# A change to a kernel

A Trainium2 kernel in Tile. Each change is traced through the code before it is run; then its result is given, and at the end why.

## The inputs

From the reference program:

~~~python
kernel_name = 'mk_sandwich_d1_jaxref_r4_d23767'
_drawn_inputs = setup_inputs
def setup_inputs(seed: int=0):
    np.random.seed(seed)
    _w = jnp.asarray
    def _L0_attn_setup():
        import jax, jax.numpy as jnp
        import numpy as np
        def log_g(x):
            return jnp.where(x >= 0, jnp.log(jax.nn.relu(x) + 0.5), -jax.nn.softplus(-x))
        key = jax.random.key(seed)
        k1, k2, k3 = jax.random.split(key, 3)
        B, S, D = (4, 1024, 512)
        D_INNER = int(D * 1.5)
        x = jax.random.normal(k1, (B, S, D), dtype=jnp.float32)
        w_hg = jax.random.normal(k2, (D, 2 * D_INNER), dtype=jnp.float32) * D ** (-0.5)
        w_out = jax.random.normal(k3, (D_INNER, D), dtype=jnp.float32) * D_INNER ** (-0.5)
        return {'x': x, 'w_hg': w_hg, 'w_out': w_out}
    _L0_attn_in = _L0_attn_setup()
    def _L0_ffn_setup():
        import jax, jax.numpy as jnp
        import numpy as np
        NUM_EXPERTS = 8
        TOP_K = 2
        EMB = 512
        MLP = 1024
        B, S = (4, 256)
        key = jax.random.key(seed)
        ks = jax.random.split(key, 5)
        scale_x = 1.0
        return {'x': jax.random.normal(ks[0], (B, S, EMB), dtype=jnp.float32), 'gate_kernel': jax.random.normal(ks[1], (EMB, NUM_EXPERTS), dtype=jnp.float32) / np.sqrt(EMB), 'w0_kernel': jax.random.normal(ks[2], (NUM_EXPERTS, EMB, MLP), dtype=jnp.float32) / np.sqrt(EMB), 'w1_kernel': jax.random.normal(ks[3], (NUM_EXPERTS, EMB, MLP), dtype=jnp.float32) / np.sqrt(EMB), 'wo_kernel': jax.random.normal(ks[4], (NUM_EXPERTS, MLP, EMB), dtype=jnp.float32) / np.sqrt(MLP)}
    _L0_ffn_in = _L0_ffn_setup()
    _d = {'L0_attn_x': _L0_attn_in['x'], 'L0_attn_w_hg': _L0_attn_in['w_hg'], 'L0_attn_w_out': _L0_attn_in['w_out'], 'L0_ffn_gate_kernel': _L0_ffn_in['gate_kernel'], 'L0_ffn_w0_kernel': _L0_ffn_in['w0_kernel'], 'L0_ffn_w1_kernel': _L0_ffn_in['w1_kernel'], 'L0_ffn_wo_kernel': _L0_ffn_in['wo_kernel']}
    _x0 = _d['L0_attn_x']
    _d['L0_attn_x'] = jax.random.normal(jax.random.fold_in(jax.random.key(seed), 1), (2, 1024, 512), dtype=_x0.dtype)
    del _x0
    return _d
def setup_inputs(seed=0):
    import zlib
    import numpy as np
    out = dict(_drawn_inputs(seed))
    spreads = {}
    factors = {}
    for name, (base, spread) in spreads.items():
        noise = np.random.default_rng([zlib.crc32(name.encode()), seed]).standard_normal(out[name].shape)
        drawn = base * np.exp(spread * noise) if base else spread * noise
        out[name] = jnp.asarray(drawn.astype(out[name].dtype))
    for name, factor in factors.items():
        out[name] = (out[name] * factor).astype(out[name].dtype)
    return out
~~~

## The kernel

This version passes the check below.

~~~python
import concourse.bass as bass
from concourse import mybir
from concourse._compat import with_exitstack
from concourse.bass import ts
F32 = mybir.dt.float32
I32 = mybir.dt.int32
U32 = mybir.dt.uint32
AF = mybir.ActivationFunctionType
ALU = mybir.AluOpType
AX = mybir.AxisListType
ET = mybir.EngineType
P = 128
EPS = 1e-5
class Op:
    __slots__ = (
        "eng", "call", "deps", "ns", "item", "lane", "count", "needed", "tick", "prio", "at", "done", "known",
        "waits", "left", "users", "batch", "load", "quiet", "columns", "follows",
    )
class Program:
    ENGINES = {"PE": "tensor", "ACT": "scalar", "DVE": "vector", "POOL": "gpsimd", "SP": "sync"}
    def __init__(self, nc):
        self.nc = nc
        self.ops = []
        self.places = {}
        self.log = {}
        self.lanes = {}
        self.item = None
    def sbuf(self, name, shape, at, dtype=F32):
        t = self.nc.alloc_sbuf_tensor_at(name, list(shape), dtype, offset=at).ap()
        size = 4
        for s in shape[1:]:
            size *= s
        self.places[t.tensor.name] = ("sbuf", at, size)
        return t
    def bank(self, name, i):
        t = self.nc.alloc_psum_tensor(name, [P, 512], F32).ap()
        self.places[t.tensor.name] = ("psum", i * 2048, 2048)
        return t
    def region(self, x):
        if not hasattr(x, "tensor"):
            return (x, 0, 1, 0, 1)
        space, at, size = self.places[x.tensor.name]
        per = size // 4
        dims = list(x.ap)
        p0, lo = divmod(x.offset, per)
        span = 1 + sum(step * (n - 1) for step, n in dims[1:])
        return (space, p0, p0 + dims[0][1], at + 4 * lo, at + 4 * (lo + span))
    def add(self, eng, call, reads, writes, ns, lane=None, batch=None, load=0, quiet=False, columns=0, after=(), follows=()):
        o = Op()
        o.eng, o.call, o.ns, o.lane, o.batch, o.load = eng, call, ns, lane, batch, load
        o.item = self.item if eng == "PE" else None
        o.columns = columns
        o.quiet = quiet
        o.prio, o.needed, o.tick, o.count = len(self.ops), False, None, None
        o.deps = {d.prio: d for d in after}
        o.follows = follows
        for x, is_write in [(x, False) for x in reads] + [(x, True) for x in writes]:
            r = self.region(x)
            kept = []
            for a in self.log.setdefault(r[0], []):
                ra, wa, oa = a
                if (is_write or wa) and ra[1] < r[2] and r[1] < ra[2] and ra[3] < r[4] and r[3] < ra[4]:
                    if oa is not o:
                        o.deps[oa.prio] = oa
                    if is_write and r[1] <= ra[1] and ra[2] <= r[2] and r[3] <= ra[3] and ra[4] <= r[4]:
                        continue
                if eng == "PE" and oa.eng == "PE" and r == ra and is_write == wa:
                    continue
                kept.append(a)
            kept.append((r, is_write, o))
            self.log[r[0]] = kept
        if lane is not None:
            state = self.lanes.setdefault(lane, [None, 0, None, []])
            if batch is None or state[2] != batch:
                for d in state[3]:
                    o.deps[d.prio] = d
                state[2], state[3] = batch, []
            state[1] += 1
            state[3].append(o)
            o.batch = state[3]
        self.ops.append(o)
        return o
    def __getattr__(self, eng):
        if eng not in self.ENGINES:
            raise AttributeError(eng)
        return Recorder(self, eng)
    def schedule(self):
        ops = self.ops
        for o in ops:
            for d in list(o.deps.values()):
                if d.lane is not None and d.batch is not o.batch:
                    o.deps.update((x.prio, x) for x in d.batch)
            assert all(p < o.prio for p in o.deps)
        for o in ops:
            o.left, o.users, o.at = len(o.deps) + len(o.follows), [], None
        for o in ops:
            for d in [*o.deps.values(), *o.follows]:
                d.users.append(o)
        ready = {e: [] for e in self.ENGINES}
        free = {e: 0.0 for e in self.ENGINES}
        inside = {e: None for e in self.ENGINES}
        queue = {e: [o for o in ops if o.eng == e] for e in self.ENGINES}
        head = {e: 0 for e in self.ENGINES}
        order = {e: [] for e in self.ENGINES}
        dma_free, total = 0.0, 0
        def release(o):
            o.at = max([d.done for d in o.deps.values()], default=0.0)
            ready[o.eng].append(o)
        for o in ops:
            if not o.left:
                release(o)
        while total < len(ops):
            best = None
            for e, rs in ready.items():
                if e == "PE":
                    if head[e] == len(queue[e]):
                        continue
                    c = queue[e][head[e]]
                    if c.at is None:
                        continue
                    c = (max(free[e], c.at), c.prio, c)
                else:
                    c = min(((max(free[e], r.at), r.prio, r) for r in rs), default=None, key=lambda c: c[:2])
                    if c is None:
                        continue
                if best is None or c[:2] < best[:2]:
                    best = c
            start, _, o = best
            e = o.eng
            ready[e].remove(o)
            head[e] += 1
            free[e] = start + o.ns
            if o.lane is None:
                o.done = start + o.ns + 60
            else:
                dma_free = max(dma_free, start) + o.load
                o.done = dma_free + 2000
            order[e].append(o)
            total += 1
            for u in o.users:
                u.left -= 1
                if not u.left:
                    release(u)
        return order
    def place(self, order):
        streams = self.ops
        position = {}
        for e, os_ in order.items():
            for i, o in enumerate(os_):
                position[o.prio] = i
        heads, sequence = {e: 0 for e in order}, []
        seen = set()
        while len(sequence) < len(streams):
            moved = False
            for e, os_ in order.items():
                while heads[e] < len(os_) and all(d in seen for d in os_[heads[e]].deps):
                    o = os_[heads[e]]
                    seen.add(o.prio)
                    sequence.append(o)
                    heads[e] += 1
                    moved = True
            assert moved, "the streams wait for each other"
        lane_counts = {}
        for o in streams:
            if o.lane is not None:
                lane_counts[o.lane] = lane_counts.get(o.lane, 0) + 16
                o.count = lane_counts[o.lane]
        last = {e: {} for e in order}
        for o in sequence:
            known = dict(last[o.eng])
            o.waits = {}
            for d in sorted(o.deps.values(), key=lambda d: -d.prio):
                if d.lane is not None:
                    key, value, tell = ("dma", d.lane), max(x.count for x in d.batch), d.batch
                elif d.eng == o.eng and (d.eng == "PE" or d.quiet):
                    continue
                else:
                    key, value, tell = ("eng", d.eng), position[d.prio], [d]
                if known.get(key, -1) >= value:
                    continue
                o.waits[key] = value
                if d.lane is None:
                    d.needed = True
                for x in tell:
                    for k, v in x.known.items():
                        known[k] = max(known.get(k, -1), v)
                known[key] = value
            last[o.eng] = known
            o.known = dict(known)
            if o.lane is None:
                o.known[("eng", o.eng)] = max(o.known.get(("eng", o.eng), -1), position[o.prio])
        for os_ in order.values():
            count = 0
            for o in os_:
                if o.lane is None:
                    count += o.needed
                    o.count = count
    def emit(self):
        nc = self.nc
        order = self.schedule()
        self.place(order)
        sems = {e: nc.alloc_semaphore(f"s_{e}") for e in order}
        for i, lane in enumerate(self.lanes):
            self.lanes[lane][0] = nc.alloc_semaphore(f"d_{i}")
        def waits(o):
            for (kind, name), value in o.waits.items():
                if kind == "dma":
                    yield self.lanes[name][0], value
                else:
                    yield sems[name], order[name][value].count
        def one(eng, o, *args):
            for s, v in waits(o):
                eng.wait_ge(s, v)
            i = o.call(eng, *args[: o.columns])
            if o.lane is not None:
                i.then_inc(self.lanes[o.lane][0], 16)
            elif o.needed:
                i.then_inc(sems[o.eng], 1)
        for e, os_ in order.items():
            eng = getattr(nc, self.ENGINES[e])
            i = 0
            while i < len(os_):
                item = os_[i].item
                if item is None:
                    one(eng, os_[i])
                    i += 1
                    continue
                k = i
                while k < len(os_) and os_[k].item is item:
                    k += 1
                for arm in eng.Switch(item.values["PE"], len(item.sizes), hint=item.label):
                    for o in os_[i:k]:
                        one(eng, o, item.sizes[arm])
                i = k
        for lane, (s, n, _, _) in self.lanes.items():
            nc.sync.wait_ge(s, 16 * n)
class Recorder:
    def __init__(self, program, eng):
        self.program, self.eng = program, eng
    def __getattr__(self, name):
        program, eng = self.program, self.eng
        def record(*args, ns=None, **kw):
            aps = [a for a in (*args, *kw.values()) if hasattr(a, "tensor")]
            out, ins = aps[0], aps[1:]
            if name == "matmul" and not kw["start"]:
                ins = [*ins, out]
            size = 1
            for s in (aps[1] if name == "bn_stats" else out).shape[1:]:
                size *= s
            if ns is None:
                ns = {"PE": 20 + 1.68 * size, "ACT": 180 + 0.83 * size, "DVE": 120 + 1.1 * size}.get(eng, 200 + 2 * size)
                if name == "tensor_tensor_scan":
                    ns = 180 + 2.1 * size
            return program.add(eng, lambda e: getattr(e, name)(*args, **kw), ins, [out], ns)
        return record
class Item:
    def __init__(self, slot, sizes):
        self.slot, self.sizes, self.values, self.label = slot, sizes, {}, f"item{slot}"
def mingru_then_moe(nc, x, w_hg, w_out, w_gate, w0, w1, wo, out):
    B, S, D = x.shape
    DI = w_out.shape[0]
    E = w_gate.shape[1]
    M = w0.shape[2]
    T = B * S
    CH = 512
    NB = T // CH
    BPS = S // CH
    NT = CH // P
    TT = T // P
    KD = D // P
    KE = DI // P
    KM = M // P
    W = 512
    REG = T + W
    STEP = 32
    NS = W // STEP
    LEAST_A = 2 * (T - CH) // E
    LEAST_Z = 2 * CH // E
    NR = (2 * T - LEAST_A - LEAST_Z + E * (W - 1)) // W
    NI = NR + 2
    MORE = NR - (2 * T - 2 * W) // W
    NQ = 4
    A = W // 32
    g = Program(nc)
    xf = x.rearrange("b s d -> (b s) d")
    of = out.rearrange("b s d -> (b s) d")
    xs = nc.dram_tensor("xs_scratch", (E * REG, D), F32, kind="Internal").ap()
    ys = nc.dram_tensor("ys_scratch", (NI * W, D), F32, kind="Internal").ap()
    at = [16512]
    def keep(name, shape, dtype=F32):
        size = 4
        for s in shape[1:]:
            size *= s
        t = g.sbuf(name, shape, at[0], dtype)
        at[0] += (size + 31) // 32 * 32
        return t
    ident = keep("ident", [P, P])
    ones = keep("ones", [P, P])
    before = keep("before", [P, P])
    x_sb = [keep(f"x{i}", [P, D]) for i in range(TT)]
    wg_sb = keep("wg", [P, KD, E])
    hot = keep("hot", [P, 2, TT, E])
    tw = keep("tw", [P, 2, TT])
    row = keep("row", [P, 2, TT])
    row_i = keep("row_i", [P, 2, TT], I32)
    where_i = keep("where_i", [P, 2, TT], I32)
    taken = keep("taken", [P, E])
    minus_half = keep("minus_half", [P, 1])
    by = keep("by", [P, 4, E])
    first_e, total, z_one, count, start_e, so_far = (
        keep(n, [P, E]) for n in ("first_e", "total", "z_one", "count", "start_e", "so_far")
    )
    z_no = keep("z_no", [P, 1])
    first_n = keep("first_n", [P, 1])
    last_n = keep("last_n", [P, 1])
    table_i = keep("table_i", [P, 3, NR], I32)
    table_a = keep("table_a", [P, 3], I32)
    table_z = keep("table_z", [P, 3], I32)
    nums = {}
    for name, shape, pattern, base in (
        ("expert", [P, NT, E], [[0, NT], [1, E]], 0),
        ("first_row", [P, E], [[REG, E]], 0),
        ("fill", [P, E, NT], [[0, E], [W, NT]], 0),
        ("item_no", [P, NR, E], [[1, NR], [0, E]], 0),
        ("steps", [P, E, NS], [[0, E], [STEP, NS]], 0),
        ("item_steps", [P, NR, NS], [[0, NR], [STEP, NS]], 0),
        ("up_to", [P, NR], [[1, NR]], 1),
    ):
        nums[name] = (keep(name, shape), g.sbuf(name + "_i", shape, 163840 + 2048 * len(nums), I32), pattern, base)
    RING = 5952
    ring_at, ring_pos, ring_n = at[0], [0], [0]
    at[0] += RING
    def little(shape, dtype=F32):
        size = 4
        for s in shape[1:]:
            size *= s
        size = (size + 31) // 32 * 32
        if ring_pos[0] + size > RING:
            ring_pos[0] = 0
        t = g.sbuf(f"little{ring_n[0]}", shape, ring_at + ring_pos[0], dtype)
        ring_pos[0] += size
        ring_n[0] += 1
        return t
    K = 1024
    base = (at[0] + 63) // 64 * 64
    weights = []
    for i in range(2):
        b = base + i * 48 * K
        weights.append(
            (
                g.sbuf(f"w0_{i}", [P, KD, M], b),
                g.sbuf(f"w1_{i}", [P, KD, M], b + 16 * K),
                g.sbuf(f"wo_{i}", [P, KM, D], b + 32 * K),
            )
        )
    u = base + 48 * K
    v = base + 96 * K
    whg_sb = g.sbuf("whg", [P, KE, 2, KD, P], u)
    wout_sb = g.sbuf("wout", [P, KE, D], u + 24 * K)
    zcs = [[g.sbuf(f"{n}{i}", [P, CH], u + 36 * K + 2048 * (2 * k + i)) for i in range(2)] for k, n in enumerate("zcs")]
    h_sb = [g.sbuf(f"h{i}", [P, KE, CH], v + i * 12 * K) for i in range(2)]
    xT = [g.sbuf(f"xT{i}", [P, KD, CH], v + 24 * K + i * 8 * K) for i in range(2)]
    y_sb = [g.sbuf(f"y{i}", [P, D], v + 40 * K + 2 * K * i) for i in range(6)]
    yT = [g.sbuf(f"yT{i}", [P, KD, P], v + 52 * K + i * 2 * K) for i in range(4)]
    xn_in = [g.sbuf(f"xn_in{i}", [P, D], v + 60 * K + i * 2 * K) for i in range(2)]
    xn_gru = [g.sbuf(f"xn_gru{i}", [P, D], v + 64 * K + i * 2 * K) for i in range(2)]
    nought = g.sbuf("nought", [P, W // P, D], v + 24 * K + 8 * K)
    xT_item = [g.sbuf(f"xTi{i}", [P, KD, A, 32], v + (0, 56)[i] * K) for i in range(2)]
    inter = [g.sbuf(f"inter{m}", [P, W], v + 8 * K + 2 * K * m) for m in range(KM)]
    z_item = [g.sbuf(f"zi{i}", [P, A, P], v + 24 * K + i * 8 * K) for i in range(2)]
    yo_item = [g.sbuf(f"yo{i}", [P, A, NQ, 32], v + 40 * K + i * 8 * K) for i in range(2)]
    si_item = [g.sbuf(f"si{i}", [P, W], v + 64 * K + i * 2 * K) for i in range(2)]
    NG = 8
    got = [[g.sbuf(f"got{c}_{i}", [P, D], base + (2 * i + c) * 2 * K) for i in range(NG)] for c in range(2)]
    assert v + 68 * K <= 229376, v + 68 * K
    banks = [g.bank(f"bank{i}", i) for i in range(8)]
    pa, pb, po, tp = banks[0:2], banks[2:4], banks[4:6], banks[6:8]
    turns = {}
    def turn(name, of_them):
        turns[name] = turns.get(name, -1) + 1
        return of_them[turns[name] % len(of_them)]
    def dma(eng, dst, src, lane, nbytes, reads=None, writes=None, batch=None, after=(), follows=()):
        made = [f if callable(f) else (lambda f=f: f) for f in (dst, src)]
        return g.add(
            eng,
            lambda e: e.dma_start(made[0](), made[1]()),
            [src] if reads is None else reads,
            [dst] if writes is None else writes,
            {"POOL": 1000}.get(eng, 60),
            lane=lane,
            batch=batch,
            load=nbytes / 320,
            after=after,
            follows=follows,
        )
    g.POOL.memset(minus_half, -0.5)
    g.POOL.memset(ones, 1.0)
    g.POOL.affine_select(
        ident, ones, pattern=[[-1, P]], compare_op=ALU.is_equal, fill=0.0, base=0, channel_multiplier=1
    )
    w_hg_v = w_hg.rearrange("(k p) (f c e) -> p c f k e", p=P, f=2, e=P)
    def load_x(n, after=()):
        for i in range(n * NT, (n + 1) * NT):
            dma("SP", x_sb[i], xf[ts(i, P), :], f"x{i}", P * D * 4, reads=[], after=after)
    load_x(0)
    for c in range(KE):
        for f in (1, 0):
            eng = "SP" if c else "ACT"
            dma(eng, whg_sb[:, c, f], w_hg_v[:, c, f], f"whg{c}_{f}", P * KD * P * 4, reads=[])
    g.ACT.activation(little([P, 1]), minus_half, AF.Sigmoid)
    load_x(1)
    dma("SP", wout_sb, w_out.rearrange("(k p) d -> p k d", p=P), "wout", P * KE * D * 4, reads=[])
    dma("SP", wg_sb, w_gate.rearrange("(k p) e -> p k e", p=P), "wg", P * KD * E * 4, reads=[])
    load_x(2)
    load_x(3)
    g.POOL.affine_select(
        before, ones, pattern=[[1, P]], compare_op=ALU.is_gt, fill=0.0, base=0, channel_multiplier=-1
    )
    for name, (f, i, pattern, from_) in nums.items():
        g.POOL.iota(i, pattern=pattern, base=from_, channel_multiplier=0)
        g.DVE.tensor_copy(f, i)
    expert, first_row, fill, item_no, steps, item_steps, up_to = (nums[n][0] for n in nums)
    g.POOL.memset(taken, 0.0)
    g.POOL.memset(nought, 0.0)
    def clear_rows(after):
        for e in range(E):
            dma(
                "SP", xs[e * REG : e * REG + W, :].rearrange("(a p) d -> p a d", p=P), nought, "nought", W * D * 4,
                writes=[("xs", "nought", e)], batch="nought", after=after,
            )
        dma(
            "SP", ys[ts(NI - 1, W), :].rearrange("(a p) d -> p a d", p=P), nought, "nought", W * D * 4,
            writes=[("ys", NI - 1, b) for b in range(NQ)], batch="nought", after=after,
        )
    def mean_and_rstd(src):
        st, mv, rstd = little([P, 6]), little([P, 2]), little([P, 1])
        g.DVE.bn_stats(st, src)
        g.DVE.bn_aggr(mv, st)
        g.DVE.tensor_scalar(rstd, mv[:, 1:2], EPS, None, ALU.add)
        g.POOL.tensor_tensor(rstd, rstd, minus_half, ALU.pow, ns=600)
        return mv[:, 0:1], rstd
    def turned(src, dst):
        pt = turn("tp", tp)
        for k in range(KD):
            g.PE.transpose(pt[:, ts(k, P)], src[:, ts(k, P)], ident)
        g.ACT.copy(dst, pt.rearrange("p (k t) -> p k t", k=KD))
    def norm_x(n):
        for t in range(NT):
            i = n * NT + t
            mean, rstd = mean_and_rstd(x_sb[i])
            xn = turn("xn_in", xn_in)
            g.DVE.tensor_scalar(xn, x_sb[i], mean, rstd, ALU.subtract, ALU.mult)
            turned(xn, xT[n % 2][:, :, ts(t, P)])
    def scan(n, chunks):
        for _ in scan_parts(n, chunks):
            pass
    def scan_parts(n, chunks):
        for ec in chunks:
            pp = {}
            for f, which in ((1, pb), (0, pa)):
                pp[f] = turn(f"g{f}", which)
                for k in range(KD):
                    last_mm[0] = g.PE.matmul(
                        pp[f], whg_sb[:, ec, f, k], xT[n % 2][:, k, :], start=(k == 0), stop=(k == KD - 1)
                    )
                if f:
                    yield
            z, c, s = (turn(f"zcs{k}", zcs[k]) for k in range(3))
            g.ACT.activation(z, pp[1], AF.Sigmoid)
            g.ACT.activation(c, pp[1], AF.Sigmoid, scale=-1.0)
            g.ACT.activation(s, pp[0], AF.Sigmoid)
            g.DVE.scalar_tensor_tensor(s, pp[0], 0.5, s, ALU.add, ALU.max)
            g.DVE.tensor_mul(z, z, s)
            g.DVE.tensor_tensor_scan(
                h_sb[n % 2][:, ec, :],
                c,
                z,
                0.0 if n % BPS == 0 else h_sb[(n - 1) % 2][:, ec, CH - 1 : CH],
                ALU.mult,
                ALU.add,
            )
    last_mm = [None]
    y_of = {}
    def project(n):
        for t in range(NT):
            i = n * NT + t
            pp = turn("po", po)
            for ec in range(KE):
                g.PE.matmul(pp, h_sb[n % 2][:, ec, ts(t, P)], wout_sb[:, ec, :], start=(ec == 0), stop=(ec == KE - 1))
            mean, rstd = mean_and_rstd(pp)
            xn = turn("xn_gru", xn_gru)
            g.DVE.tensor_scalar(xn, pp, mean, rstd, ALU.subtract, ALU.mult)
            g.DVE.tensor_add(x_sb[i], x_sb[i], xn)
            mean, rstd = mean_and_rstd(x_sb[i])
            y = y_of[i] = turn("y", y_sb)
            g.DVE.tensor_scalar(y, x_sb[i], mean, rstd, ALU.subtract, ALU.mult)
    routed = {}
    def turn_y(n):
        routed[n] = [turn("yT", yT) for t in range(NT)]
        for t in range(NT):
            turned(y_of[n * NT + t], routed[n][t])
    def route(n):
        mine = slice(n * NT, (n + 1) * NT)
        mx, ix, lg = little([P, NT, 8]), little([P, NT, 8], U32), little([P, NT, E])
        pl = turn("tp", tp)[:, 0 : NT * E].rearrange("p (t e) -> p t e", t=NT)
        for t in range(NT):
            for k in range(KD):
                g.PE.matmul(pl[:, t, :], routed[n][t][:, k, :], wg_sb[:, k, :], start=(k == 0), stop=(k == KD - 1), ns=230)
        g.DVE.tensor_copy(lg, pl)
        for t in range(NT):
            g.DVE.max(mx[:, t, :], lg[:, t, :])
            g.DVE.max_index(ix[:, t, :], mx[:, t, :], lg[:, t, :])
        fx = little([P, NT, 2])
        g.DVE.tensor_copy(fx, ix[:, :, 0:2])
        for c in range(2):
            g.DVE.tensor_tensor(
                hot[:, c, mine, :], expert, fx[:, :, c : c + 1].to_broadcast([P, NT, E]), ALU.is_equal
            )
        both = little([P, NT, E])
        g.DVE.tensor_add(both, hot[:, 0, mine, :], hot[:, 1, mine, :])
        prior = little([P, NT, E])
        g.DVE.tensor_copy(prior[:, 0, :], taken)
        for t in range(1, NT):
            g.DVE.tensor_add(prior[:, t, :], prior[:, t - 1, :], both[:, t - 1, :])
        g.DVE.tensor_add(taken, prior[:, NT - 1, :], both[:, NT - 1, :])
        df = little([P, NT])
        g.DVE.tensor_sub(df, mx[:, :, 0], mx[:, :, 1])
        g.ACT.activation(tw[:, 0, mine], df, AF.Sigmoid)
        g.ACT.activation(tw[:, 1, mine], df, AF.Sigmoid, scale=-1.0)
        routed[n] = both, prior
    def rank(n):
        mine = slice(n * NT, (n + 1) * NT)
        both, prior = (a.rearrange("p t e -> p (t e)") for a in routed[n])
        pr = turn("tp", tp)[:, 0 : NT * E]
        g.PE.matmul(pr, before, both, start=True, stop=False, ns=280)
        g.PE.matmul(pr, ones, prior, start=False, stop=True, ns=280)
        ranks = little([P, NT, E])
        g.DVE.tensor_add(
            ranks, pr.rearrange("p (t e) -> p t e", t=NT), first_row.unsqueeze(1).to_broadcast([P, NT, E])
        )
        for c in range(2):
            pick = little([P, NT, E])
            g.DVE.tensor_mul(pick, ranks, hot[:, c, mine, :])
            g.DVE.tensor_reduce(row[:, c, mine], pick, AX.X, ALU.add)
        g.DVE.tensor_scalar(row_i[:, :, mine], row[:, :, mine], float(W), None, ALU.add)
        for i in range(n * NT, (n + 1) * NT):
            for c in range(2):
                g.add(
                    "POOL",
                    lambda e, c=c, i=i: e.indirect_dma_start(
                        xs, bass.IndirectOffsetOnAxis(ap=row_i[:, c, i : i + 1], axis=0), y_of[i], None
                    ),
                    [row_i[:, c, i : i + 1], y_of[i]], [("xs", c, i)], 1270, lane=f"xs{i}", batch=i,
                    load=P * D * 4 / 320,
                )
    def counts():
        pc = turn("tp", tp)[:, 0:E]
        g.PE.matmul(pc, ones, taken, start=True, stop=True, ns=280)
        return pc
    def most(of_expert, ns=None):
        mx, ix, f, one = little([P, 8]), little([P, 8], U32), little([P, 1]), little([P, E])
        g.DVE.max(mx, of_expert)
        g.DVE.max_index(ix, mx, of_expert)
        g.DVE.tensor_copy(f, ix[:, 0:1])
        g.DVE.tensor_scalar(one, expert[:, 0, :], f, None, ALU.is_equal)
        return mx[:, 0:1], f, one
    def in_steps(n):
        over, size = little([P, NS]), little([P, 1])
        g.DVE.tensor_scalar(over, steps[:, 0, :], n, None, ALU.is_lt)
        g.DVE.tensor_reduce(size, over, AX.X, ALU.add)
        return size
    def first_table():
        pc = counts()
        g.DVE.tensor_copy(so_far, pc)
        mx, f, one = most(so_far)
        g.DVE.tensor_scalar(first_n, mx, float(W), None, ALU.min)
        g.DVE.scalar_tensor_tensor(table_a[:, 1:2], f, float(REG), first_n, ALU.mult, ALU.add)
        g.DVE.tensor_copy(table_a[:, 0:1], f)
        g.DVE.tensor_scalar(table_a[:, 2:3], in_steps(first_n), -float(LEAST_A // STEP), None, ALU.add)
        g.DVE.tensor_scalar(first_e, one, first_n, None, ALU.mult)
    def other_tables():
        pc = counts()
        g.DVE.tensor_copy(total, pc)
        new = little([P, E])
        g.DVE.tensor_sub(new, total, so_far)
        mx, f, one = most(new)
        g.DVE.tensor_copy(last_n, mx)
        g.DVE.tensor_copy(z_no, f)
        g.DVE.tensor_copy(z_one, one)
        left, width = by[:, 1, :], by[:, 2, :]
        g.DVE.tensor_sub(left, total, first_e)
        z = little([P, E])
        g.DVE.tensor_scalar(z, one, last_n, None, ALU.mult)
        g.DVE.tensor_sub(left, left, z)
        over = little([P, E, NT])
        g.DVE.tensor_tensor(over, left.unsqueeze(2).to_broadcast([P, E, NT]), fill, ALU.is_gt)
        g.DVE.tensor_reduce(count, over, AX.X, ALU.add)
        used, spare = little([P, 1]), little([P, MORE])
        g.DVE.tensor_reduce(used, count, AX.X, ALU.add)
        g.DVE.tensor_scalar(used, used, -1.0, float(NR), ALU.mult, ALU.add)
        g.DVE.tensor_scalar(spare, up_to[:, 0:MORE], used, None, ALU.is_le)
        for i in range(MORE):
            length, parts = little([P, E]), little([P, E])
            g.DVE.tensor_scalar(parts, count, 1.0, None, ALU.max)
            g.DVE.reciprocal(parts, parts)
            g.DVE.tensor_mul(length, left, parts)
            _, _, one = most(length)
            g.DVE.scalar_tensor_tensor(count, one, spare[:, i : i + 1], count, ALU.mult, ALU.add)
        fit = little([P, E, NS])
        g.DVE.tensor_mul(fit, steps, count.unsqueeze(2).to_broadcast([P, E, NS]))
        g.DVE.tensor_tensor(fit, left.unsqueeze(2).to_broadcast([P, E, NS]), fit, ALU.is_gt)
        g.DVE.tensor_reduce(width, fit, AX.X, ALU.add)
        g.DVE.tensor_scalar(width, width, float(STEP), None, ALU.mult)
        end, start = little([P, E]), start_e
        g.DVE.tensor_tensor_scan(end, ones[:, 0:E], count, 0.0, ALU.mult, ALU.add)
        g.DVE.tensor_sub(start, end, count)
        three, step = little([P, 3, E]), little([P, 3, E])
        at_start = little([P, E])
        g.DVE.tensor_mul(at_start, width, start)
        g.DVE.tensor_add(three[:, 0, :], left, at_start)
        g.DVE.tensor_add(by[:, 0, :], first_row, first_e)
        g.DVE.tensor_sub(three[:, 1, :], by[:, 0, :], at_start)
        g.DVE.tensor_copy(three[:, 2, :], width)
        g.DVE.tensor_copy(step, three)
        g.DVE.tensor_sub(step[:, :, 0 : E - 1], three[:, :, 0 : E - 1], three[:, :, 1:E])
        later = little([P, NR, E])
        g.DVE.tensor_tensor(later, end.unsqueeze(1).to_broadcast([P, NR, E]), item_no, ALU.is_gt)
        sums = little([P, 3, NR])
        for i in range(3):
            part = little([P, NR, E])
            g.DVE.tensor_mul(part, later, step[:, i : i + 1, :].to_broadcast([P, NR, E]))
            g.DVE.tensor_reduce(sums[:, i, :], part, AX.X, ALU.add)
        past, ends, size = little([P, NR]), little([P, NR]), little([P, NR])
        g.DVE.tensor_reduce(past, later, AX.X, ALU.add)
        g.DVE.tensor_scalar(past, past, -1.0, float(E), ALU.mult, ALU.add)
        g.DVE.tensor_scalar(table_i[:, 0, :], past, float(E - 1), None, ALU.min)
        before_it = little([P, NR])
        g.DVE.tensor_mul(before_it, sums[:, 2, :], item_no[:, :, 0])
        g.DVE.tensor_sub(size, sums[:, 0, :], before_it)
        g.DVE.tensor_tensor(size, size, sums[:, 2, :], ALU.min)
        g.DVE.tensor_add(ends, sums[:, 1, :], before_it)
        g.DVE.tensor_add(table_i[:, 1, :], ends, size)
        many, n_steps = little([P, NR, NS]), little([P, NR])
        g.DVE.tensor_tensor(many, size.unsqueeze(2).to_broadcast([P, NR, NS]), item_steps, ALU.is_gt)
        g.DVE.tensor_reduce(n_steps, many, AX.X, ALU.add)
        g.DVE.tensor_scalar(table_i[:, 2, :], n_steps, -1.0, 0.0, ALU.add, ALU.max)
        z_row, z_at = little([P, E]), little([P, 1])
        g.DVE.tensor_add(z_row, total, first_row)
        g.DVE.tensor_mul(z_row, z_row, z_one)
        g.DVE.tensor_reduce(z_at, z_row, AX.X, ALU.add)
        g.DVE.tensor_copy(table_z[:, 1:2], z_at)
        g.DVE.tensor_copy(table_z[:, 0:1], z_no)
        g.DVE.tensor_scalar(table_z[:, 2:3], in_steps(last_n), -float(LEAST_Z // STEP), None, ALU.add)
        g.DVE.tensor_scalar(by[:, 3, :], start, 2.0, float(W), ALU.add, ALU.mult)
    def places(c):
        n = TT
        of_pair = [little([P, n]) for _ in range(4)]
        for i in range(4):
            pick = little([P, n, E])
            g.DVE.tensor_mul(
                pick, hot[:, c], by[:, i : i + 1, :].to_broadcast([P, n, E])
            )
            g.DVE.tensor_reduce(of_pair[i], pick, AX.X, ALU.add)
        start, length, width, slot = of_pair
        r = little([P, n])
        g.DVE.tensor_sub(r, row[:, c, :], start)
        cuts, no = little([P, n, NR]), little([P, n])
        g.DVE.tensor_mul(
            cuts, width.unsqueeze(2).to_broadcast([P, n, NR]), up_to.unsqueeze(1).to_broadcast([P, n, NR])
        )
        g.DVE.tensor_tensor(cuts, r.unsqueeze(2).to_broadcast([P, n, NR]), cuts, ALU.is_ge)
        g.DVE.tensor_reduce(no, cuts, AX.X, ALU.add)
        ends, at_ = little([P, n]), little([P, n])
        g.DVE.scalar_tensor_tensor(ends, no, 1.0, width, ALU.add, ALU.mult)
        g.DVE.tensor_tensor(ends, ends, length, ALU.min)
        g.DVE.scalar_tensor_tensor(at_, no, float(W), slot, ALU.mult, ALU.add)
        g.DVE.tensor_add(at_, at_, r)
        g.DVE.tensor_sub(at_, at_, ends)
        other, is_it = little([P, n]), little([P, n])
        g.DVE.scalar_tensor_tensor(other, r, float(W), at_, ALU.add, ALU.subtract)
        g.DVE.tensor_scalar(is_it, r, 0.0, None, ALU.is_lt)
        g.DVE.tensor_mul(other, other, is_it)
        z, is_z = little([P, n]), little([P, n])
        g.DVE.tensor_sub(z, r, length)
        g.DVE.tensor_scalar(is_z, z, 0.0, None, ALU.is_ge)
        g.DVE.tensor_scalar(z, z, last_n, float(NI * W), ALU.subtract, ALU.add)
        g.DVE.tensor_sub(z, z, at_)
        g.DVE.tensor_mul(z, z, is_z)
        g.DVE.tensor_add(at_, at_, other)
        g.DVE.tensor_add(where_i[:, c, :], at_, z)
    def register(item, engine, eng_type, key, cell, hi):
        return g.add(
            engine,
            lambda e: item.values.__setitem__(
                key, nc.values_load(cell, engines=[eng_type], min_val=0, max_val=hi)
            ),
            [cell], [], 300, quiet=True,
        )
    sizes = [STEP * (i + 1) for i in range(NS)]
    first = Item(0, sizes[LEAST_A // STEP - 1 :])
    last = Item(NI - 1, sizes[LEAST_Z // STEP - 1 :])
    items = [first] + [Item(j, sizes) for j in range(1, NI - 1)] + [last]
    def cells(it, k):
        if it is first or it is last:
            return (table_a if it is first else table_z)[0:1, k : k + 1]
        return table_i[0:1, k, it.slot - 1 : it.slot]
    def fetch(it):
        j = it.slot
        at_row = register(it, "SP", ET.SP, "row", cells(it, 1), E * REG - W)
        of_e = register(it, "SP", ET.SP, "expert", cells(it, 0), E - 1)
        z = z_item[j % 2]
        blocks = range(NB - 1 if it is first else NB)
        a, b, c = weights[j % 2]
        def up_half(half, follows=()):
            for name, t, src in (("a", a, w0), ("b", b, w1)):
                dma(
                    "SP", t[:, :, ts(half, M // 2)],
                    lambda src=src: src[bass.ds(it.values["expert"], 1), :, ts(half, M // 2)].rearrange(
                        "o (p k) m -> p (o k) m", k=KD
                    ),
                    f"{name}{j % 2}{half}", D * M * 2, reads=[], after=[of_e], follows=follows,
                )
        def tokens():
            return [
                dma(
                    "SP", z[ts(b, 32)],
                    lambda b=b: xs[bass.ds(it.values["row"], W), ts(b, P)].rearrange("(a i) f -> i a f", i=32),
                    f"z{j % 2}", W * P * 4,
                    reads=[("xs", "nought", e) for e in range(E)]
                    + [("xs", c, n * NT + t) for c in range(2) for n in blocks for t in range(NT)],
                    batch=f"z{j}", after=[at_row],
                )
                for b in range(NQ)
            ]
        up_half(0)
        z_loads = tokens()
        up_half(1, follows=z_loads)
        for half in range(2):
            dma(
                "SP", c[:, ts(half, KM // 2), :],
                lambda half=half: wo[bass.ds(it.values["expert"], 1), ts(half, M // 2), :].rearrange(
                    "o (k p) d -> p (o k) d", p=P
                ),
                f"c{j % 2}{half}", D * M * 2, reads=[], after=[of_e], follows=z_loads,
            )
    def turn_in(it):
        j = it.slot
        g.DVE.transpose(xT_item[j % 2], z_item[j % 2].rearrange("p a (j k) -> p k a j", k=KD), ns=3900)
    def branch(its):
        group = table_i[0:1, 2, its[0].slot - 1 : its[-1].slot] if len(its) > 1 else cells(its[0], 2)
        def load(e):
            _, values = nc.values_load_multi_w_load_instructions(
                group, engines=[ET.PE], min_val=0, max_val=len(its[0].sizes) - 1,
                skip_runtime_bounds_check_because="it is a count of steps that are at most that many",
            )
            for it, value in zip(its, values):
                it.values["PE"] = value
        g.add("PE", load, [group], [], 300, quiet=True)
    def run(it, between=None):
        j = it.slot
        a, b, c = weights[j % 2]
        g.item = it
        xt = xT_item[j % 2].rearrange("p k a i -> p k (a i)")
        down = [po[0], po[1], tp[0], tp[1]]
        def mm(dst, w, rhs, first, last):
            g.add(
                "PE",
                lambda e, n: e.matmul(dst[:, W - n : W], w, rhs[:, W - n : W], start=first, stop=last),
                [w, rhs] if first else [w, rhs, dst], [dst], 862, columns=1,
            )
        def down_part(m, q):
            mm(down[q], c[:, m, ts(q, P)], inter[m], m == 0, m == KM - 1)
        LAG = 4
        for m in range(KM):
            p0, p1 = turn("g0", pa), turn("g1", pb)
            for dst, w in ((p0, a), (p1, b)):
                for k in range(KD):
                    mm(dst, w[:, k, ts(m, P)], xt[:, k, :], k == 0, k == KD - 1)
            si = turn("si", si_item)
            g.ACT.activation(si, p0, AF.Silu)
            g.DVE.tensor_mul(inter[m], si, p1)
            if between and m in between:
                between[m]()
            if m >= LAG:
                for q in range(NQ):
                    down_part(m - LAG, q)
            if m == KM - 2 and it is not first and it is not last:
                after = items[j + 1]
                g.add(
                    "PE", lambda e: e.switch_hint(after.values["PE"], len(after.sizes), label=after.label),
                    [], [], 100, quiet=True,
                )
        yo = yo_item[j % 2]
        for q in range(NQ):
            for m in range(KM - LAG, KM):
                down_part(m, q)
            g.DVE.transpose(yo[:, :, q, :], down[q].rearrange("p (a i) -> p a i", i=32))
        for b in range(NQ):
            dma(
                "ACT" if it is last and b % 2 else "SP", ys[ts(j, W), ts(b, P)].rearrange("(a i) f -> i a f", i=32),
                yo[ts(b, 32)].rearrange("p a c j -> p a (c j)"),
                f"yo{j % 2}_{b}", W * P * 4, writes=[("ys", j, b)],
            )
        g.item = None
    def finish(n):
        slots = range(NI if n == NB - 1 else NI - 1)
        source = ys[0 : len(slots) * W, :]
        for i in range(n * NT, (n + 1) * NT):
            y0, y1 = got[0][i % NG], got[1][i % NG]
            for c, dst in ((0, y0), (1, y1)):
                g.add(
                    "POOL",
                    lambda e, c=c, i=i, dst=dst: e.indirect_dma_start(
                        dst, None, source, bass.IndirectOffsetOnAxis(ap=where_i[:, c, i : i + 1], axis=0)
                    ),
                    [where_i[:, c, i : i + 1]] + [("ys", j, b) for j in slots for b in range(NQ)], [dst], 1270,
                    lane=f"got{i % NG}", batch=i, load=P * D * 4 / 320,
                )
            g.ACT.activation(y0, y0, AF.Copy, scale=tw[:, 0, i : i + 1])
            g.DVE.scalar_tensor_tensor(y0, y1, tw[:, 1, i : i + 1], y0, ALU.mult, ALU.add)
            mean, rstd = mean_and_rstd(y0)
            g.DVE.tensor_scalar(y0, y0, mean, rstd, ALU.subtract, ALU.mult)
            g.DVE.tensor_add(
                y1.rearrange("p (c b j) -> p b c j", c=NQ, b=NQ), y0.rearrange("p (b c j) -> p b c j", c=NQ, b=NQ),
                x_sb[i].rearrange("p (c b j) -> p b c j", c=NQ, b=NQ),
            )
            dma("SP", of[ts(i, P), :], y1, f"out{i % NG}", P * D * 4, writes=[("out", i)])
    norm_x(0)
    scan(0, range(0, 2))
    clear_rows([last_mm[0]])
    scan(0, range(2, 4))
    norm_x(1)
    scan(0, range(4, KE))
    scan(1, range(0, 4))
    norm_x(2)
    scan(1, range(4, KE))
    project(0)
    scan(2, range(0, 1))
    turn_y(0)
    scan(2, range(1, 2))
    route(0)
    scan(2, range(2, 3))
    rank(0)
    scan(2, range(3, 4))
    norm_x(3)
    scan(2, range(4, KE))
    project(1)
    scan(3, range(0, 1))
    turn_y(1)
    scan(3, range(1, 2))
    route(1)
    scan(3, range(2, 3))
    rank(1)
    project(2)
    scan(3, range(3, 4))
    turn_y(2)
    scan(3, range(4, 5))
    route(2)
    half = scan_parts(3, range(5, KE))
    next(half)
    rank(2)
    first_table()
    fetch(first)
    turn_in(first)
    next(half, None)
    project(3)
    branch([first])
    def last_tables():
        rank(3)
        other_tables()
    run(first, {0: lambda: turn_y(3), 1: lambda: route(3), 2: last_tables})
    branch(items[1:-1])
    branch([last])
    for it in items[1:3]:
        fetch(it)
    turn_in(items[1])
    for c in range(2):
        places(c)
    for j in range(1, NI):
        if j + 1 < NI:
            turn_in(items[j + 1])
        run(items[j])
        if j + 2 < NI:
            fetch(items[j + 2])
    for n in range(NB):
        finish(n)
    g.emit()
@with_exitstack
def kernel_body(ctx, tc, *args):
    with tc.tile_critical():
        mingru_then_moe(tc.nc, *args)
_INS = [
    "L0_attn_x",
    "L0_attn_w_hg",
    "L0_attn_w_out",
    "L0_ffn_gate_kernel",
    "L0_ffn_w0_kernel",
    "L0_ffn_w1_kernel",
    "L0_ffn_wo_kernel",
]
_OUTS = [((2, 1024, 512), "float32")]
def kernel(**inputs):
    import numpy as _np
    import concourse.bacc as _bacc
    import concourse.tile as _tile
    from concourse import mybir as _mybir
    from concourse.bass_utils import run_bass_kernel_spmd as _run
    nc = _bacc.Bacc("TRN2", target_bir_lowering=False, num_devices=1)
    arrays, args = {}, []
    for name in _INS:
        a = _np.ascontiguousarray(inputs[name])
        arrays[f"in_{name}_dram"] = a
        args.append(nc.dram_tensor(f"in_{name}_dram", a.shape, _mybir.dt.from_np(a.dtype), kind="ExternalInput").ap())
    for i, (shape, dtype) in enumerate(_OUTS):
        dt = _mybir.dt.from_np(_np.dtype(dtype))
        args.append(nc.dram_tensor(f"out_{i}_dram", shape, dt, kind="ExternalOutput").ap())
    with _tile.TileContext(nc) as tc:
        kernel_body(tc, *args)
    r = _run(nc, [arrays], core_ids=[0])
    got = tuple(r.results[0][f"out_{i}_dram"] for i in range(len(_OUTS)))
    return got[0]
~~~

## The check

Each version is built for the chip and then run in the instruction-level simulator with its race detector on. The run must end, and the outputs must be finite and agree with the reference within bounds. A version can fail by a data race, a semaphore race, a deadlock, NaN or inf, wrong values, a read of memory that it has not written, or a refusal by the build. The simulator fills memory that was never written with NaN and refuses most reads of bytes that still belong to an earlier tile. Tile gives a tile its slot at its first write; tiles of one tag take their slots in the order in which the code first writes them, while other ready work may be reordered; a deadlock over slots is found when the kernel is built. The race detector takes semaphore waits and drains, with what follows from them, as order. Queue order serves between TensorE's matmuls and transposes, except in the row-tile case below; on another engine it does not order a compute instruction's write after an earlier compute instruction's read, whatever the distance. It also counts as data races, when nothing orders them, two engines on one PSUM bank and 32-partition quadrant, reads included; two matmuls from different row tiles of one tiling mode into one bank and quadrant; and two Pool instructions in which different Q7 cores both read or both write the same 16 partitions, the cores being counted from each operand's start partition. A wait on an engine's compute instruction covers its earlier compute instructions. Most reads of SBUF or PSUM bytes last written under another tensor's name are refused, padding included.

## Change 1, to the kernel above

~~~diff
--- before.py
+++ after.py
@@ -2,6 +2,7 @@
 from concourse import mybir
 from concourse._compat import with_exitstack
 from concourse.bass import ts
+from concourse.expressions import RuntimeValue
 F32 = mybir.dt.float32
 I32 = mybir.dt.int32
 U32 = mybir.dt.uint32
@@ -14,7 +15,7 @@
 class Op:
     __slots__ = (
         "eng", "call", "deps", "ns", "item", "lane", "count", "needed", "tick", "prio", "at", "done", "known",
-        "waits", "left", "users", "batch", "load", "quiet", "columns", "follows",
+        "waits", "left", "users", "batch", "load", "quiet", "columns", "follows", "urgent",
     )
 class Program:
     ENGINES = {"PE": "tensor", "ACT": "scalar", "DVE": "vector", "POOL": "gpsimd", "SP": "sync"}
@@ -45,13 +46,14 @@
         p0, lo = divmod(x.offset, per)
         span = 1 + sum(step * (n - 1) for step, n in dims[1:])
         return (space, p0, p0 + dims[0][1], at + 4 * lo, at + 4 * (lo + span))
-    def add(self, eng, call, reads, writes, ns, lane=None, batch=None, load=0, quiet=False, columns=0, after=(), follows=()):
+    def add(self, eng, call, reads, writes, ns, lane=None, batch=None, load=0, quiet=False, columns=0, after=(), follows=(), urgent=False):
         o = Op()
         o.eng, o.call, o.ns, o.lane, o.batch, o.load = eng, call, ns, lane, batch, load
         o.item = self.item if eng == "PE" else None
         o.columns = columns
         o.quiet = quiet
         o.prio, o.needed, o.tick, o.count = len(self.ops), False, None, None
+        o.urgent = urgent
         o.deps = {d.prio: d for d in after}
         o.follows = follows
         for x, is_write in [(x, False) for x in reads] + [(x, True) for x in writes]:
@@ -120,7 +122,10 @@
                         continue
                     c = (max(free[e], c.at), c.prio, c)
                 else:
-                    c = min(((max(free[e], r.at), r.prio, r) for r in rs), default=None, key=lambda c: c[:2])
+                    c = min(
+                        ((max(free[e], r.at), r.prio - len(ops) * r.urgent, r) for r in rs), default=None,
+                        key=lambda c: c[:2],
+                    )
                     if c is None:
                         continue
                 if best is None or c[:2] < best[:2]:
@@ -239,7 +244,7 @@
         self.program, self.eng = program, eng
     def __getattr__(self, name):
         program, eng = self.program, self.eng
-        def record(*args, ns=None, **kw):
+        def record(*args, ns=None, urgent=False, **kw):
             aps = [a for a in (*args, *kw.values()) if hasattr(a, "tensor")]
             out, ins = aps[0], aps[1:]
             if name == "matmul" and not kw["start"]:
@@ -251,7 +256,7 @@
                 ns = {"PE": 20 + 1.68 * size, "ACT": 180 + 0.83 * size, "DVE": 120 + 1.1 * size}.get(eng, 200 + 2 * size)
                 if name == "tensor_tensor_scan":
                     ns = 180 + 2.1 * size
-            return program.add(eng, lambda e: getattr(e, name)(*args, **kw), ins, [out], ns)
+            return program.add(eng, lambda e: getattr(e, name)(*args, **kw), ins, [out], ns, urgent=urgent)
         return record
 class Item:
     def __init__(self, slot, sizes):
@@ -357,14 +362,16 @@
     v = base + 96 * K
     whg_sb = g.sbuf("whg", [P, KE, 2, KD, P], u)
     wout_sb = g.sbuf("wout", [P, KE, D], u + 24 * K)
-    zcs = [[g.sbuf(f"{n}{i}", [P, CH], u + 36 * K + 2048 * (2 * k + i)) for i in range(2)] for k, n in enumerate("zcs")]
+    zcs = [
+        [g.sbuf(f"{n}{i}", [P, CH], base + 36 * K + 2048 * (2 * k + i)) for i in range(2)] for k, n in enumerate("zcs")
+    ]
     h_sb = [g.sbuf(f"h{i}", [P, KE, CH], v + i * 12 * K) for i in range(2)]
     xT = [g.sbuf(f"xT{i}", [P, KD, CH], v + 24 * K + i * 8 * K) for i in range(2)]
-    y_sb = [g.sbuf(f"y{i}", [P, D], v + 40 * K + 2 * K * i) for i in range(6)]
+    y_sb = [g.sbuf(f"y{i}", [P, D], (v + 40 * K if i < 6 else u + 24 * K) + 2 * K * i) for i in range(8)]
     yT = [g.sbuf(f"yT{i}", [P, KD, P], v + 52 * K + i * 2 * K) for i in range(4)]
     xn_in = [g.sbuf(f"xn_in{i}", [P, D], v + 60 * K + i * 2 * K) for i in range(2)]
     xn_gru = [g.sbuf(f"xn_gru{i}", [P, D], v + 64 * K + i * 2 * K) for i in range(2)]
-    nought = g.sbuf("nought", [P, W // P, D], v + 24 * K + 8 * K)
+    nought = g.sbuf("nought", [P, W // P, D], v + 40 * K)
     xT_item = [g.sbuf(f"xTi{i}", [P, KD, A, 32], v + (0, 56)[i] * K) for i in range(2)]
     inter = [g.sbuf(f"inter{m}", [P, W], v + 8 * K + 2 * K * m) for m in range(KM)]
     z_item = [g.sbuf(f"zi{i}", [P, A, P], v + 24 * K + i * 8 * K) for i in range(2)]
@@ -379,7 +386,7 @@
     def turn(name, of_them):
         turns[name] = turns.get(name, -1) + 1
         return of_them[turns[name] % len(of_them)]
-    def dma(eng, dst, src, lane, nbytes, reads=None, writes=None, batch=None, after=(), follows=()):
+    def dma(eng, dst, src, lane, nbytes, reads=None, writes=None, batch=None, after=(), follows=(), load=None):
         made = [f if callable(f) else (lambda f=f: f) for f in (dst, src)]
         return g.add(
             eng,
@@ -389,20 +396,23 @@
             {"POOL": 1000}.get(eng, 60),
             lane=lane,
             batch=batch,
-            load=nbytes / 320,
+            load=load or nbytes / 320,
             after=after,
             follows=follows,
         )
     g.POOL.memset(minus_half, -0.5)
     g.POOL.memset(ones, 1.0)
     g.POOL.affine_select(
-        ident, ones, pattern=[[-1, P]], compare_op=ALU.is_equal, fill=0.0, base=0, channel_multiplier=1
+        ident, ones, pattern=[[-1, P]], compare_op=ALU.is_equal, fill=0.0, base=0, channel_multiplier=1, ns=300
     )
     w_hg_v = w_hg.rearrange("(k p) (f c e) -> p c f k e", p=P, f=2, e=P)
-    def load_x(n, after=()):
+    def load_x(n, engines=("SP",)):
         for i in range(n * NT, (n + 1) * NT):
-            dma("SP", x_sb[i], xf[ts(i, P), :], f"x{i}", P * D * 4, reads=[], after=after)
-    load_x(0)
+            dma(
+                engines[i % len(engines)], x_sb[i], xf[ts(i, P), :], f"x{i}", P * D * 4, reads=[],
+                load=None if n else (2400, 800)[i > 0],
+            )
+    load_x(0, ("SP", "ACT"))
     for c in range(KE):
         for f in (1, 0):
             eng = "SP" if c else "ACT"
@@ -414,14 +424,13 @@
     load_x(2)
     load_x(3)
     g.POOL.affine_select(
-        before, ones, pattern=[[1, P]], compare_op=ALU.is_gt, fill=0.0, base=0, channel_multiplier=-1
+        before, ones, pattern=[[1, P]], compare_op=ALU.is_gt, fill=0.0, base=0, channel_multiplier=-1, ns=300
     )
     for name, (f, i, pattern, from_) in nums.items():
-        g.POOL.iota(i, pattern=pattern, base=from_, channel_multiplier=0)
+        g.POOL.iota(i, pattern=pattern, base=from_, channel_multiplier=0, ns=300)
         g.DVE.tensor_copy(f, i)
     expert, first_row, fill, item_no, steps, item_steps, up_to = (nums[n][0] for n in nums)
     g.POOL.memset(taken, 0.0)
-    g.POOL.memset(nought, 0.0)
     def clear_rows(after):
         for e in range(E):
             dma(
@@ -437,7 +446,7 @@
         g.DVE.bn_stats(st, src)
         g.DVE.bn_aggr(mv, st)
         g.DVE.tensor_scalar(rstd, mv[:, 1:2], EPS, None, ALU.add)
-        g.POOL.tensor_tensor(rstd, rstd, minus_half, ALU.pow, ns=600)
+        g.POOL.tensor_tensor(rstd, rstd, minus_half, ALU.pow, ns=600, urgent=True)
         return mv[:, 0:1], rstd
     def turned(src, dst):
         pt = turn("tp", tp)
@@ -449,12 +458,9 @@
             i = n * NT + t
             mean, rstd = mean_and_rstd(x_sb[i])
             xn = turn("xn_in", xn_in)
-            g.DVE.tensor_scalar(xn, x_sb[i], mean, rstd, ALU.subtract, ALU.mult)
+            g.DVE.tensor_scalar(xn, x_sb[i], mean, rstd, ALU.subtract, ALU.mult, urgent=True)
             turned(xn, xT[n % 2][:, :, ts(t, P)])
     def scan(n, chunks):
-        for _ in scan_parts(n, chunks):
-            pass
-    def scan_parts(n, chunks):
         for ec in chunks:
             pp = {}
             for f, which in ((1, pb), (0, pa)):
@@ -463,8 +469,6 @@
                     last_mm[0] = g.PE.matmul(
                         pp[f], whg_sb[:, ec, f, k], xT[n % 2][:, k, :], start=(k == 0), stop=(k == KD - 1)
                     )
-                if f:
-                    yield
             z, c, s = (turn(f"zcs{k}", zcs[k]) for k in range(3))
             g.ACT.activation(z, pp[1], AF.Sigmoid)
             g.ACT.activation(c, pp[1], AF.Sigmoid, scale=-1.0)
@@ -826,6 +830,7 @@
             )
             dma("SP", of[ts(i, P), :], y1, f"out{i % NG}", P * D * 4, writes=[("out", i)])
     norm_x(0)
+    g.POOL.memset(nought, 0.0, ns=1900)
     scan(0, range(0, 2))
     clear_rows([last_mm[0]])
     scan(0, range(2, 4))
@@ -845,24 +850,20 @@
     norm_x(3)
     scan(2, range(4, KE))
     project(1)
+    project(2)
+    turn_y(1)
     scan(3, range(0, 1))
-    turn_y(1)
+    route(1)
+    turn_y(2)
     scan(3, range(1, 2))
-    route(1)
+    rank(1)
+    route(2)
     scan(3, range(2, 3))
-    rank(1)
-    project(2)
-    scan(3, range(3, 4))
-    turn_y(2)
-    scan(3, range(4, 5))
-    route(2)
-    half = scan_parts(3, range(5, KE))
-    next(half)
     rank(2)
     first_table()
+    scan(3, range(3, KE))
     fetch(first)
     turn_in(first)
-    next(half, None)
     project(3)
     branch([first])
     def last_tables():
~~~

### Trace

1. Hunks in order.
- Unused import `RuntimeValue`.
- `urgent` added to `Op`, `add`, `record`; it lowers the priority key in `schedule` for engines other than PE.
- `zcs` moves from `u + 36K` to `base + 36K`.
- `y_sb` grows to 8; `y6`, `y7` at `u + 24K + 2K*i`.
- `nought` moves from `v + 32K` to `v + 40K`.
- `dma` gains `load`; `ns=300` on Pool setup; block 0 of x alternates SP and ACT.
- The `nought` memset moves after `norm_x(0)`.
- `pow` and the `xn` normalisation become urgent.
- `scan_parts` folds into `scan`.
- New order: `project(1)`, `project(2)`, `turn_y(1)`, scan chunk 0, `route(1)`, `turn_y(2)`, chunk 1, `rank(1)`, `route(2)`, chunk 2, `rank(2)`, `first_table()`, chunks 3..5, `fetch(first)`, `turn_in(first)`, `project(3)`.

2. Constants: T=2048, NB=4, NT=4, KD=4, KE=6, KM=8, E=8, NS=16. NR=(4096−384−128+4088)//512=14, NI=16. Offsets: u=base+48K, v=base+96K. The top, v+68K, is unchanged. The file defining `RuntimeValue` is not printed; the name is never used.

3. `add` makes dependencies by byte overlap in the order of the text. So overlaps are ordered as written, and among the hazards left are a write placed in the text before the last read of older data, or a name changing under a reader.

4. `y6`, `y7`. `y6` is u+36K..38K and `y7` is u+38K..40K. Does it clip `wout_sb`? That is 6·512·4=12K from u+24K, ending at u+36K exactly: no overlap. The bytes are those `zcs` left. They also lie in `wo_1` of `weights[1]` (u+32K..48K), first written by `fetch(items[1])`, after `run(first)`, inside which `rank(3)` is the last reader of any y. The scatter lists `y_of[i]` as a read, so the load waits for its batch.

5. The y rotation, tile i to slot i%8. `project(0)`: y0..y3. `project(1)`: y4..y7. `project(2)`: y0..y3; block 0's readers `turn_y(0)` and `rank(0)` come earlier in the text. `project(3)`: y4..y7; `turn_y(1)` and `rank(1)` are earlier. Eight tiles are live between `project(2)` and `rank(1)`, and eight slots hold them. y0..y5 end at v+52K where `yT` begins.

6. `nought` is [P,4,512], 8K, v+40K..48K, the bytes of y0..y3. The memset precedes `clear_rows`, whose nine DMAs read it on lane "nought". `project(0)` then writes y0..y3. Does a write wait for all nine? Reads are all kept in the log, and `schedule` adds `d.batch`; the wait is `max(x.count for x in d.batch)` = 144. Writing y0 covers only a quarter of the region, so the entries stay for y1..y3. Nothing reads `nought` afterwards; the zeros in `xs` and `ys` are tracked by their keys.

7. `zcs` is six 2K tiles, base+36K..48K, inside `wo_0` (base+32K..48K). `fetch(first)` writes `c[:, 0:4, :]` (32K..40K) and `c[:, 4:8, :]` (40K..48K). In the old order half of chunk 5 followed the fetch; now `scan(3, range(3, KE))` stands before `fetch(first)`, so both loads depend on the last ACT writes and DVE reads of `zcs`, and no `zcs` write follows. The staging tiles `name_i` sit at 163840+: base is 16512 plus 32K of x plus roughly 13K, near 62K, so v is near 158K; they lie in `h_sb`, as before, away from all moved tiles. `got` spans base..base+32K, below `zcs`.

8. `h_sb` and `xT`. `project(2)` reads h0 after `scan(2, range(4, KE))` finishes it. `scan(3)` reads `h_sb[0][:, ec, 511:512]` as its start value and `xT[1]` from `norm_x(3)`. `turn_in(first)` writes `xT_item[0]` at v..v+8K over h0 chunks 0..3; all `scan(3)` chunks now precede it. `z_item[0]` overlays `xT[0]`, last read by `scan(2)`. `project(3)` reads h1 with all six chunks written; `inter` (v+8K..24K) is written later, in `run(first)`.

9. `yT` and `routed`. `turn_y(1)` takes yT0..3, `route(1)` reads them, and only then does `turn_y(2)` overwrite them. `routed[1]` and `routed[2]` are separate keys. `taken` is updated by `route(1)`, `route(2)`, then read by `first_table`.

10. The ring of 5952 bytes: `both` and `prior` must survive from `route(n)` to `rank(n)`. Between `route(1)` and `rank(1)` stand `turn_y(2)` and a scan, which allocate nothing; likewise for block 2. `route` takes 128·5+32+32=704 bytes, `rank` 384, one `mean_and_rstd` 96, a `project` 768. The wrap point is unchanged until `project(1)`, and no value lives across more than one such call. A wrap overwrites only consumed values, ordered by overlap. Padding is never read.

11. PSUM. `po` alternates over eight tiles in the two projects; each group's first matmul depends on the DVE readers of the bank. For `tp`, `route` uses columns 0..31 and `rank` likewise, while `turned` uses the whole bank. Could ACT's copy of a full bank collide with a matmul into columns 0..31? The regions overlap, so the matmul waits for the copy. After `pl` or `pr`, the transpose k=0 overlaps columns 0..31 and waits for the DVE read; k=1..3 follow in PE order. `counts` (columns 0..7) overlaps every earlier use. In `scan`, ACT reads `pp[0]` and DVE reads it after, tied by `s`; `pp[1]` is read by ACT alone. The removed `yield` carried no waits.

12. `urgent` picks only among released instructions, so dependencies hold; waits use `position` in the final order. Each instruction enters `order` after its dependencies, so the streams are acyclic. Lane counts follow text order: each new ACT load (x1, x3) has its own lane, waited at 16. ACT is a legal HWDGE issuer per the Trainium skill, "DMA: Bandwidth & Descriptors". `load` is 2400 for i=0, 800 for i=1..3, None otherwise.

13. Pool neighbours. The detector counts different Q7 cores on the same 16 partitions; `pow`, `iota`, `memset` and `affine_select` all start at partition 0 over 128 partitions, so each core keeps its own. Same-engine dependencies get a semaphore, since only PE and `quiet` are skipped. `first_table` now precedes three scan chunks; its register readers come in `fetch` and `branch([first])`, with no rewrite of `table_a`.

14. `wait` pruning through `known`: a DMA's `known` holds what its issuer had waited for, and is passed on only with its batch's full count, so new issuers add no false order.

15. No fault was found. The riskiest new access is the load of `wo_0` over `zcs`, closed by `scan(3, range(3, KE))` standing before `fetch(first)`; next are y0..y3 over `nought`, closed by the batch wait of 144. The residual risks are the unprinted import and a schedule-dependent race. The forecast is a pass.

Verdict before the run: it passes the check (chance of passing: 82 in 100).

### Result

The version passed the check. It also gave the right result on a Trainium2 chip.

## Why change 1 passed

A near version read memory that it had not written, or went out of bounds:

~~~text
RuntimeError: Attempt to read data for sbuf tensor wo_0_113 (id: 62) accessed memory that's potentially conflicting with
  - z0_119 (line 30, id: 68)
~~~

From that version to this one:

~~~diff
--- before.py
+++ after.py
@@ -862,6 +862,6 @@
     rank(2)
     first_table()
+    scan(3, range(3, KE))
     fetch(first)
-    scan(3, range(3, KE))
     turn_in(first)
     project(3)
~~~

The change moves `zcs` to `base + 36 * K`: six tiles of 2K, filling base+36K..48K. `wo_0` lies at base+32K..48K, so `z0` (36K..38K) and `z1` (38K..40K) sit inside `c[:, 0:4, :]`, and the other four tiles fill `c[:, 4:8, :]`.

The deciding rule comes from the code: `add` orders overlapping accesses as the text records them, so the last writer in the text owns the bytes. With `scan(3, range(3, KE))` before `fetch(first)`, both loads of `wo_0` wait for the last accesses to `zcs`, and `down_part` in `run(first)` reads weights.

The near version swaps those two lines. The loads come first, then chunks 3, 4 and 5 write all six tiles over the weights. The message names `wo_0_113` read against `z0_119`; only `down_part` reads `wo_0`, and its slice for m=2, base+36K..38K, is exactly the bytes of `z0`. The refusal is the check's rule on bytes last written under another tensor's name. On a chip those matmuls would take scan values as weights (not run).

In the kernel before the change, part of chunk 5 also followed `fetch(first)`, but `zcs` then lay at `u + 36 * K`, inside `wo_1`, which is loaded only after `run(first)`.

The trace in hindsight. Step 7 decided it: it placed `zcs` inside `wo_0` and closed the overlap with `scan(3, range(3, KE))` standing before `fetch(first)`, the order the near version breaks.

Step 10 holds: in every block nothing is allocated in the ring between `route(n)` and `rank(n)`, so `both` and `prior` survive, and its sizes are right (704, 384, 96, 768).

Step 2 rested on the unprinted module of `RuntimeValue`, and step 7 put `base` near 62K and v near 158K, about 2K too high with K = 1024: `base` is 61376 and v is 159680. The staging tiles from 163840 still lie in `h_sb`. The result settles the import and shows no race in the emitted schedule on the paths that ran.

To carry over. When a scratch tile moves into bytes that a later load fills, in a kernel that orders overlaps by text order, check that every write of the scratch tile stands before that load in the call sequence.
